# A change to a kernel

A Trainium2 kernel in Tile. Each change is traced through the code before it is run; then its result is given, and at the end why.

## The inputs

From the reference program:

~~~python
kernel_name = 'mk_gnn_preln_d1_gnn_r8_98e71b'
_drawn_inputs = setup_inputs
def setup_inputs(seed: int=0):
    np.random.seed(seed)
    _w = jnp.asarray
    def _rec_inputs():
        import jax
        import jax.numpy as jnp
        _gk = jax.random.key(seed)
        x = -0.0005121 + 1.001 * jax.random.normal(jax.random.fold_in(_gk, 1), (12500, 64), jnp.float32)
        _s = jax.random.randint(jax.random.fold_in(_gk, 2), (100000,), 0, 12500, jnp.int32)
        _d = jax.random.randint(jax.random.fold_in(_gk, 3), (100000,), 0, 12500, jnp.int32)
        _loop = jnp.arange(12500, dtype=jnp.int32)
        src = jnp.concatenate([_s, _d, _loop])
        dst = jnp.concatenate([_d, _s, _loop])
        _o = jnp.argsort(dst, stable=True)
        src = src[_o]
        dst = dst[_o]
        edge_weight1 = jax.random.uniform(jax.random.fold_in(_gk, 12), (212500, 1), jnp.float32, 0.0, 0.999999)
        return (x, src, dst, edge_weight1)
    x, src, dst, edge_weight1 = _rec_inputs()
    def _L0_gnn_setup():
        import jax, jax.numpy as jnp
        import numpy as np
        N_NODES = 6250
        N_EDGES = 100000
        NODE_NF = 64
        HIDDEN_NF = 128
        def _linear_params(key, fan_in, fan_out):
            kw, kb = jax.random.split(key)
            bound = 1.0 / np.sqrt(fan_in)
            W = jax.random.uniform(kw, (fan_in, fan_out), minval=-bound, maxval=bound, dtype=jnp.float32)
            b = jax.random.uniform(kb, (fan_out,), minval=-bound, maxval=bound, dtype=jnp.float32)
            return (W, b)
        key = jax.random.key(seed)
        ks = jax.random.split(key, 8)
        h = jax.random.normal(ks[0], (N_NODES, NODE_NF), dtype=jnp.float32)
        row = jax.random.randint(ks[1], (N_EDGES,), 0, N_NODES)
        col = jax.random.randint(ks[2], (N_EDGES,), 0, N_NODES)
        dist = jax.random.uniform(ks[3], (N_EDGES, 1), dtype=jnp.float32)
        eW1, eb1 = _linear_params(ks[4], 2 * NODE_NF + 1, HIDDEN_NF)
        eW2, eb2 = _linear_params(ks[5], HIDDEN_NF, HIDDEN_NF)
        nW1, nb1 = _linear_params(ks[6], HIDDEN_NF + NODE_NF, HIDDEN_NF)
        nW2, nb2 = _linear_params(ks[7], HIDDEN_NF, NODE_NF)
        return {'h': h, 'row': row, 'col': col, 'dist': dist, 'eW1': eW1, 'eb1': eb1, 'eW2': eW2, 'eb2': eb2, 'nW1': nW1, 'nb1': nb1, 'nW2': nW2, 'nb2': nb2}
    _L0_gnn_all = _L0_gnn_setup()
    _L0_gnn_in = {k: v for k, v in _L0_gnn_all.items() if k in ('eW1', 'eb1', 'eW2', 'eb2', 'nW1', 'nb1', 'nW2', 'nb2')}
    del _L0_gnn_all
    return {'x': x, 'src': src, 'dst': dst, 'edge_weight1': edge_weight1, 'L0_gnn_eW1': _L0_gnn_in['eW1'], 'L0_gnn_eb1': _L0_gnn_in['eb1'], 'L0_gnn_eW2': _L0_gnn_in['eW2'], 'L0_gnn_eb2': _L0_gnn_in['eb2'], 'L0_gnn_nW1': _L0_gnn_in['nW1'], 'L0_gnn_nb1': _L0_gnn_in['nb1'], 'L0_gnn_nW2': _L0_gnn_in['nW2'], 'L0_gnn_nb2': _L0_gnn_in['nb2']}
def setup_inputs(seed=0):
    import zlib
    import numpy as np
    out = dict(_drawn_inputs(seed))
    spreads = {}
    factors = {'edge_weight1': 43.543, 'L0_gnn_eb1': 2.706, 'L0_gnn_nb1': 4.602}
    for name, (base, spread) in spreads.items():
        noise = np.random.default_rng([zlib.crc32(name.encode()), seed]).standard_normal(out[name].shape)
        drawn = base * np.exp(spread * noise) if base else spread * noise
        out[name] = jnp.asarray(drawn.astype(out[name].dtype))
    for name, factor in factors.items():
        out[name] = (out[name] * factor).astype(out[name].dtype)
    return out
~~~

## The kernel

This version passes the check below. Parts that the changes do not touch are left out, as marked.

~~~python
import itertools
from contextlib import ExitStack
import concourse.bass as bass
import concourse.tile as tile
from concourse import mybir
from concourse._compat import with_exitstack
from concourse.masks import make_identity
F32 = mybir.dt.float32
F16 = mybir.dt.float16
BF16 = mybir.dt.bfloat16
I32 = mybir.dt.int32
AF = mybir.ActivationFunctionType
OP = mybir.AluOpType
AX = mybir.AxisListType
PSUM = bass.MemoryType.PSUM
DRAM = bass.MemoryType.DRAM
P = 128
L = 125
WL = 30
STEP = 15
SPAN = 7 * STEP + WL
FRONT = 16
FEW = 12
NQR = 4
BLK = 1024
QR = BLK // NQR
TB = BLK // P
PAIR = 2 * BLK
BEYOND = 20
G = 4
W = 144
EPS = 1e-5
LEVELS = [(1, 18, 0), (1, 32, 0), (2, 58, 32), (2, 79, 96), (2, 101, 96), (2, 123, 96), (2, 145, 96), (2, 165, 128)]
LEVELS += [(1, 184, 0), (1, 194, 32), (1, 202, 96), (1, 208, 128)]
ENDS = [P * sum(n for n, _, _ in LEVELS[: w + 1]) for w in range(len(LEVELS))]
SURE = [end - spare for end, (_, _, spare) in zip(ENDS, LEVELS)]
ROWS = ENDS[-1]
CAP = ROWS // P
FIRST = 4
ZP, ZB = 96, 5
FILL0, FILL_EACH, FILL_LATE = 22, 2, 8
AFTER = mybir.DependencyInfo(mybir.DependencyClass.Sync, mybir.DependencyReason.DATA)
def rows_of(ap, parts):
    return bass.AP(tensor=ap.tensor, offset=ap.offset, ap=[[0, parts], [1, ap.shape[-1]]])
@with_exitstack
def tile_gnn(ctx: ExitStack, tc: tile.TileContext, x, src, dst, ew, eW1, eb1, eW2, eb2, nW1, nb1, nW2, nb2, out):
    nc = tc.nc
    N, D = x.shape
    H = eW2.shape[0]
    E = src.shape[0]
    assert D == 64 and H == P and N % L == 0
    NB = N // L
    assert NB % G == 0 and NB <= P
    NP = -(-E // PAIR)
    LAST = E - (NP - 1) * PAIR
    PAD = PAIR - LAST
    assert LEVELS[-1][1] == -(-E // BLK) and PAD < BLK and PAD % FEW == 0 and (-PAD) % QR >= FEW
    const = ctx.enter_context(tc.tile_pool(name="const", bufs=1))
    dram = ctx.enter_context(tc.tile_pool(name="dram", bufs=1, space=DRAM))
    q = dram.tile([(NB * CAP + 1) * P, W], F32, name="q")
    zeros = const.tile([ZP, P * G * W // ZP], F32, name="zeros")
# ... lines 62 to 71 left out
    def fill(w, B, r):
        part = quads[B : B + ZB, r * G * W : min(r + P, ENDS[w]) * G * W].rearrange("b (r n) -> r b n", r=ZP)
        i = nc.scalar.dma_start(part, zeros[:, None, : part.shape[-1]].to_broadcast(list(part.shape))).ins
        for group in ("rows", "loads"):
            tc.declare_no_dep(i, group=group, reason="rows of ranks that lie before the empty slots")
        tc.add_to_no_dep_group(f"fills{w}", i)
        filled[w].append(i.name)
    def rows16(dma, to, of):
        for part in (slice(0, 112), slice(112, L)):
            dma(to[part], of[part])
    CH = 12
    NE, EARLY = 16, 30
    x_rows = x.rearrange("(l b) d -> l b d", b=NB)
    ident = const.tile([P, P], F32, name="ident")
    make_identity(nc, ident)
    identb = const.tile([P, P], BF16, name="identb")
    nc.vector.tensor_copy(identb, ident)
    part_i = const.tile([P, 1], I32, name="part_i")
    nc.gpsimd.iota(part_i, pattern=[[0, 1]], base=0, channel_multiplier=1)
    part = const.tile([P, 1], F32, name="part")
    nc.vector.tensor_copy(part, part_i)
    part1 = const.tile([P, 1], F32, name="part1")
    nc.vector.tensor_scalar(part1, part, 1.0, None, op0=OP.add)
    nodes_i = const.tile([P, L], I32, name="nodes_i")
    nc.gpsimd.iota(nodes_i, pattern=[[1, L]], base=1, channel_multiplier=0)
    ahead_i = const.tile([P, P], I32, name="ahead_i")
    nc.gpsimd.iota(ahead_i, pattern=[[1, P]], base=0, channel_multiplier=-1)
    early_i = const.tile([P, TB, TB], I32, name="early_i")
    nc.gpsimd.iota(early_i, pattern=[[1, TB], [-1, TB]], base=0, channel_multiplier=0)
    nodes1 = const.tile([P, L], F32, name="nodes1")
    nc.vector.tensor_copy(nodes1, nodes_i)
    w1 = const.tile([P, 2, H], F32, name="w1")
    w1n = const.tile([P, H], F32, name="w1n")
# ... lines 105 to 108 left out
    eb1b = const.tile([P, H], F32, name="eb1b")
    nc.gpsimd.dma_start(eb1b, rows_of(eb1, P))
    w1d = const.tile([P, H], F32, name="w1d")
    nc.gpsimd.dma_start(w1d, rows_of(eW1[2 * D : 2 * D + 1, :], P))
    w2 = const.tile([P, H], F32, name="w2")
    nc.gpsimd.dma_start(w2, eW2)
    w1g = const.tile([P, H], F32, name="w1g")
    nc.gpsimd.dma_start(w1g, nW1[D:, :])
    w2n = const.tile([P, D], F32, name="w2n")
    nc.gpsimd.dma_start(w2n, nW2)
    nb1c = const.tile([P, 1], F32, name="nb1c")
    nc.gpsimd.dma_start(nb1c, bass.AP(tensor=nb1.tensor, offset=nb1.offset, ap=[[1, P], [1, 1]]))
    b2r = const.tile([1, G, H], F32, name="b2r")
    nc.gpsimd.dma_start(b2r, bass.AP(tensor=eb2.tensor, offset=eb2.offset, ap=[[0, 1], [0, G], [1, H]]))
    eb2r = b2r[:, 0, :]
    nb2b = const.tile([P, D], F32, name="nb2b")
    nc.gpsimd.dma_start(nb2b, rows_of(nb2, P))
    same = const.tile([P, 1], F32, name="same")
    plus = const.tile([P, 1], F32, name="plus")
    nc.vector.tensor_scalar(plus, part, -15.5, 1.0 / 32, op0=OP.add, op1=OP.mult)
    nc.vector.tensor_scalar(plus, plus, float(3 * 2**22), None, op0=OP.add)
    nc.vector.tensor_scalar(plus, plus, -float(3 * 2**22), None, op0=OP.add)
    nc.vector.scalar_tensor_tensor(same, plus, -32.0, part, op0=OP.mult, op1=OP.add)
    nc.vector.tensor_scalar(plus, same, float(WL + 1), None, op0=OP.is_equal)
    nc.vector.scalar_tensor_tensor(same, plus, -1e6, same, op0=OP.mult, op1=OP.add)
    ones = const.tile([1, P], F32, name="ones")
    nc.vector.memset(ones, 1.0)
    before = const.tile([P, P], BF16, name="before")
    nc.vector.tensor_scalar(before, ahead_i, 0.0, float(G), op0=OP.is_gt, op1=OP.mult)
    rest = const.tile([P, P], BF16, name="rest")
    nc.vector.tensor_scalar(rest, ahead_i, 0.5, float(G), op0=OP.is_lt, op1=OP.mult)
    early = const.tile([P, TB, TB], F32, name="early")
    nc.vector.tensor_scalar(early, early_i, 0.0, float(G), op0=OP.is_gt, op1=OP.mult)
    bad = const.tile([P, 2], F32, name="bad")
    nc.vector.memset(bad, 0.0)
    ta = dram.tile([P * NB, H], F32, name="ta")
    tb = dram.tile([P * NB, H], F32, name="tb")
    dests = dram.tile([NP, NQR, 2, QR], BF16, name="dests")
    tb0 = dram.tile([FRONT + P * NE, H], F32, name="tb0")
    ta_buckets, tb_buckets = (t.rearrange("(l b) f -> l b f", b=NB) for t in (ta, tb))
    def product(s, hr, ps, tag, to):
        abs_ = []
        for a in range(2):
            half = slice(a * D, (a + 1) * D)
            ab = ps.tile([P, G // 2, H], F32, name="ab", tag=tag)
            for i in range(G // 2):
                nc.tensor.matmul(ab[:, i], hr[half, i, :], w1[half, s, :], start=True, stop=True)
            abs_.append(ab)
        for a in range(2):
            nc.scalar.copy(to.rearrange("l (i a) h -> l a i h", a=2)[:, a], abs_[a])
    hd = dram.tile([P, NB // 2, P], F32, name="hd")
    bkE = const.tile([P, 2 * TB, NP], F32, name="bkE")
    locE = const.tile([P, 2 * TB, NP], F32, name="locE")
    offE = const.tile([P, 2 * TB, NP], F32, name="offE")
    base_i = const.tile([1, NP], I32, name="base_i")
    NW = 3
    wins = [const.tile([P, 2, 2, H], F32, name=f"win{i}") for i in range(NW)]
    for win in wins:
        nc.vector.memset(win, 0.0)
    def extra_rows(dma):
        dma(tb0[:FRONT], zeros[:FRONT, :H])
        for win in wins:
            for i, row in enumerate((eW1[2 * D : 2 * D + 1, :], eb1)):
                of = bass.AP(tensor=row.tensor, offset=row.offset, ap=[[0, 2], [0, 2], [1, H]])
                for a in range(2):
                    dma(win[a * 32 + WL + i :: 64, :, a, :], of)
    out_rows = out.rearrange("(l b) d -> l b d", b=NB)
    def nodes_in(B, sb):
        b = B * G
        xr = sb.tile([L, G, D], F32, name="xr")
        rows16(nc.sync.dma_start, xr, x_rows[:, b : b + G, :])
        nc.gpsimd.tensor_tensor(xr, xr, nb2b[:L, None, :].to_broadcast([L, G, D]), op=OP.add)
        hr = sb.tile([P, G // 2, P], F32, name="hrn")
        nc.sync.dma_start(hr, hd[:, b // 2 : b // 2 + G // 2, :])
        return xr, hr
    def nodes(B, xr, hr, ps, sb, tag):
        b = B * G
        zs = sb.tile([P, 2, G // 2, L], F32, name="zs")
        z = [ps.tile([P, G // 2, L], F32, name="z", tag=tag) for _ in range(2)]
        for a in range(2):
            nc.tensor.matmul(z[a], w1g, aggT[:, b + a : b + G : 2, :], start=True, stop=False)
        for a in range(2):
            half = slice(a * D, (a + 1) * D)
            nc.tensor.matmul(z[a], w1n[half, :], hr[half, :, :L], start=False, stop=True)
        for a in range(2):
            nc.scalar.activation(zs[:, a], z[a], AF.Silu, bias=nb1c)
        yield
        o = ps.tile([L, G, D], F32, name="o", tag=tag)
        for t in range(G):
            nc.tensor.matmul(o[:, t, :], zs[:, t % 2, t // 2, :], w2n, start=True, stop=True)
        yield
        os_ = sb.tile([L, G, D], F32, name="os")
# ... lines 201 to 203 left out
    NQ = 4
    ld = ctx.enter_context(tc.tile_pool(name="ld", bufs=2))
    wk = ctx.enter_context(tc.tile_pool(name="wk", bufs=2))
    cnt = ctx.enter_context(tc.tile_pool(name="cnt", bufs=1))
    qsp = ctx.enter_context(tc.tile_pool(name="qs", bufs=8))
    top = ctx.enter_context(tc.tile_pool(name="to", bufs=4))
    with ExitStack() as work:
        mm = work.enter_context(tc.tile_pool(name="mm", bufs=4, space=PSUM))
        p2p = work.enter_context(tc.tile_pool(name="p2", bufs=2, space=PSUM))
        sgp = work.enter_context(tc.tile_pool(name="sg", bufs=1, space=PSUM))
        work.enter_context(
            tc.manual_schedule(
                engines={mybir.EngineType.PE, mybir.EngineType.DVE, mybir.EngineType.Activation, mybir.EngineType.SP}
            )
        )
        full = sgp.tile([P, NB], F32, name="full")
        nc.tensor.matmul(full, before, identb[:, :NB], start=True, stop=True)
        nc.vector.memset(full, -1.0)
        mine = cnt.tile([P, TB, NB], F32, name="mine")
        sums = []
        blk, lists = {}, {}
        nblocks = -(-E // BLK)
        needed = [min(w for w, (_, end, _) in enumerate(LEVELS) if s < end) for s in range(nblocks)]
        def load_rows(s):
            if s < nblocks:
                p, g = s // 2, s % 2
                if g == 0:
                    bc = ld.tile([P, 2, QR], BF16, name="bc")
                    lists[p] = [bc, None]
                bc, _ = lists[p]
                if g == 0 or p == 0:
                    m = 1 if p == 0 else 2
                    r = dests[p, 0, g]
                    of = bass.AP(tensor=r.tensor, offset=r.offset, ap=[[2 * QR, NQR], [0, 32], [1, m * QR]])
                    nc.sync.dma_start(bc[:, g : g + m].rearrange("p g e -> p (g e)"), of)
                blk[s] = [bc[:, g]]
        def windows(p):
            table, front, end = (tb, FRONT, NB * P) if 2 * p >= EARLY else (tb0, 0, NE * P)
            if p == 0:
                table, end = tb0[: FRONT + G * P], G * P
            assert 2 * p < EARLY or len(done_b) == NB // G
            at = nc.sync.value_load(base_i[:, p : p + 1], min_val=front, max_val=FRONT + end - SPAN)
            for a in range(NQR):
                rows = table[bass.ds(at - front, SPAN), :]
                of = [[H, WL], [NQR * STEP * H, 2], [1, H]]
                of = bass.AP(tensor=rows.tensor, offset=rows.offset + a * STEP * H, ap=of)
                nc.sync.dma_start(wins[p % NW][a * 32 : a * 32 + WL, :, a % 2, :], of)
        def load(s):
            if s < nblocks:
                p, g = s // 2, s % 2
                if g == 0:
                    if p != 1:
                        windows(p)
                    lists[p][1] = ld.tile([P, 2, QR], F32, name="pick")
                blk[s] += [wins[p % NW][:, g], lists[p][1][:, g]]
            if s:
                load_rows(s + 1)
        def weights(s):
            if s < nblocks:
                p, g = s // 2, s % 2
                pick = lists[p][1][:, g]
                e0 = s * BLK
                m = 1 if p == 0 or e0 + 2 * BLK > E else 2
                if m == 2 or e0 + BLK <= E:
                    of = bass.AP(tensor=ew.tensor, offset=ew.offset + e0, ap=[[QR, NQR], [BLK, m], [1, QR]])
                    nc.sync.dma_start(lists[p][1][WL::32, g : g + m, :], of)
                else:
                    for a in range(NQR):
                        m = min(QR, E - e0 - a * QR)
                        if m > 0:
                            of = bass.AP(tensor=ew.tensor, offset=ew.offset + e0 + a * QR, ap=[[m, 1], [1, m]])
                            nc.sync.dma_start(pick[a * 32 + WL : a * 32 + WL + 1, :m], of)
        def count(s):
            if s > 0:
                nc.tensor.matmul(full, rest, sums.pop(), start=False, stop=True, skip_group_check=True)
            if s < nblocks:
                bc, win, pick = blk[s]
                p, g = s // 2, s % 2
                whole = p > 0 and (2 * p + 2) * BLK <= E
                buckets = bkE[:, g * TB : (g + 1) * TB, p]
                oh = wk.tile([P, TB, NB], BF16, name="oh")
                nc.vector.tensor_tensor(
                    oh,
                    nodes1[:, None, :NB].to_broadcast([P, TB, NB]),
                    buckets[:, :, None].to_broadcast([P, TB, NB]),
                    op=OP.is_equal,
                )
                each = wk.tile([P, NB], BF16, name="each")
                with nc.allow_low_precision("whole numbers up to eight"):
                    nc.vector.tensor_reduce(each, oh.rearrange("p t b -> p b t"), AX.X, OP.add)
                sums.append(each)
            limits = [(SURE[w], OP.is_gt) for w in ready_at if s == ready_at[w]]
            closed = s > 0 and (s == nblocks or needed[s] != needed[s - 1])
            if closed:
                limits.append((SURE[needed[s - 1]], OP.is_lt))
            if s == nblocks:
                limits.append((ROWS, OP.is_gt))
            if limits:
                u = wk.tile([P, NB], F32, name="u")
                v = wk.tile([P, 1], F32, name="v")
            for limit, op in limits:
                nc.vector.tensor_scalar(u, full, float(G * limit - 1), None, op0=op)
                nc.vector.tensor_reduce(v, u, AX.X, OP.max)
                nc.vector.tensor_tensor(bad[:, 1:2], bad[:, 1:2], v, op=OP.add)
            if s == nblocks:
                return
            if closed and LEVELS[needed[s - 1]][2]:
                nc.vector.tensor_scalar(full, full, float(G * ENDS[needed[s - 1]] - 1), None, op0=OP.max)
            if not whole:
                nc.vector.tensor_scalar(pick, bc, same, plus, op0=OP.is_equal, op1=OP.add)
            elif g == 0:
                nc.vector.tensor_scalar(lists[p][1], lists[p][0], same, plus, op0=OP.is_equal, op1=OP.add)
            yield
            if g == 0 or not whole:
                weights(s)
            nc.tensor.matmul(full, before, each, start=False, stop=True, skip_group_check=True)
            if g == 0:
                assert p in scaled
                both = bkE[:, :, p].rearrange("p (g t) -> p g t", g=2)
                wide = [P, 2, TB, TB]
                eq = wk.tile(wide, F32, name="eq")
                nc.vector.tensor_tensor(
                    eq, both[:, :, :, None].to_broadcast(wide), both[:, :, None, :].to_broadcast(wide), op=OP.is_equal
                )
                nc.vector.tensor_tensor(eq, eq, early[:, None].to_broadcast(wide), op=OP.mult)
                pre = wk.tile([P, 2 * TB], F32, name="pre")
                nc.vector.tensor_reduce(pre.rearrange("p (g t) -> p g t", g=2), eq, AX.X, OP.add)
                nc.vector.tensor_tensor(offE[:, :, p], offE[:, :, p], pre, op=OP.add)
            yield
            nc.vector.tensor_tensor(mine, oh, full[:, None, :].to_broadcast([P, TB, NB]), op=OP.mult)
            rank = wk.tile([P, TB], F32, name="rank")
            nc.vector.tensor_reduce(rank, mine, AX.X, OP.add)
            to = top.tile([P, TB], I32, name="to")
            nc.vector.scalar_tensor_tensor(
                to, rank, float(G * ROWS - 1), offE[:, g * TB : (g + 1) * TB, p], op0=OP.min, op1=OP.add
            )
            blk[s].append(to)
            yield
        def send(s):
            p, g = s // 2, s % 2
            assert p in scaled
            _, win, pick, to = blk.pop(s)
            n = min(BLK, E - s * BLK)
            nt = -(-n // P)
            yield
            halves = [[sum(4 * i + 2 * a + t < nt for a in range(2)) for t in range(2)] for i in range(2)]
            qps = [mm.tile([P, 2, 2, H], F32, name="qp", tag="mm") for _ in range(2)]
            for t in range(2):
                for i, n_of in enumerate(halves):
                    if n_of[t]:
                        at = slice(64 * i, 64 * i + 64)
                        nc.tensor.matmul(
                            qps[i][:, t, : n_of[t]], pick[at, t * P : (t + 1) * P], win[at, : n_of[t]], start=True, stop=True
                        )
            parts = []
            for i, qp in enumerate(qps):
                qs = qsp.tile([P, 2, 2, W], F32, name="qs")
                same = [(slice(0, 2), 2)] if halves[i] == [2, 2] else [
                    (slice(t, t + 1), k) for t, k in enumerate(halves[i]) if k
                ]
                for ts, k in same:
                    nc.scalar.copy(qs[:, ts, :k, :H], qp[:, ts, :k, :])
                parts.append((i, same, qs))
            for i, same, qs in parts:
                places = locE[:, g * TB : (g + 1) * TB, p].rearrange("p (i a t) -> p i t a", a=2, i=2)
                for ts, k in same:
                    at = places[:, i, ts, :k]
                    nc.scalar.copy(qs[:, ts, :k, H:], at[:, :, :, None].to_broadcast(list(at.shape) + [W - H]))
                for a in range(2):
                    for t in range(2):
# ... lines 374 to 376 left out
                        k = min(P, n - j * P)
                        ins = nc.gpsimd.indirect_dma_start(
                            out=q[:],
                            out_offset=bass.IndirectOffsetOnAxis(ap=to[:k, j : j + 1], axis=0),
                            in_=qs[:k, t, a, :],
                            in_offset=None,
                        ).ins
                        tc.declare_no_dep(ins, group="rows", reason="each edge has a row of its own")
                        tc.declare_no_dep(ins, group="loads", reason="loaded ranks were full before")
                        for w in filled:
                            if s < ready_at[w]:
                                tc.declare_no_dep(ins, group=f"fills{w}", reason="ranks before the empty slots")
                            for zeroed in filled[w] if s >= ready_at[w] else []:
                                tc.add_manual_dep(ins, zeroed, AFTER)
                        tc.add_to_no_dep_group("rows", ins)
                        tc.add_to_no_dep_group(f"rows{needed[s]}", ins)
                        last_rows[s] = ins
                yield
        last_rows = {}
        def send_all(s0, s1):
            for s in range(s0, s1):
                load(s + 2)
                i, rest = divmod(s - FILL0, FILL_EACH)
                if rest == 0 and 0 <= i < len(fills):
                    fill(*fills[i])
                for j, _ in enumerate(itertools.zip_longest(count(s + 1), send(s))):
                    pending[needed[s]] -= j == PIECES - 1
                    yield
        batches = [(w, B, n) for w, (n, _, _) in enumerate(LEVELS) for B in range(NB // G)]
        steps = [(w, B, n, g) for w, B, n in batches for g in range(n)]
        PIECES = 1 + TB // G
        pending = [needed.count(w) for w in range(len(LEVELS))]
        batch, st = {}, {}
        most = max(n for _, _, n in batches)
        def fetch(i):
            if i >= len(batches):
# ... lines 413 to 415 left out
            while B not in done_a:
                next(feed)
            at = B * G * ROWS + G * (ENDS[c] - n * P)
            qt = ld2.tile([P, G * most, W], F32, name="qt")
            ins = nc.sync.dma_start(
                qt[:, : G * n, :].rearrange("p j w -> p (j w)"),
                q[at : at + G * n * P, :].rearrange("(p j) w -> p (j w)", p=P),
            ).ins
            for later in range(c + 1, len(LEVELS)):
                tc.declare_no_dep(ins, group=f"rows{later}", reason="these ranks were full before")
            tc.add_manual_dep(ins, last_rows[LEVELS[c][1] - 1].name, AFTER)
            tc.add_to_no_dep_group("loads", ins)
            a = ld2.tile([P, G, H], F32, name="a")
            nc.sync.dma_start(a, ta_buckets[:, B * G : B * G + G])
            batch[c, B] = [qt, a, None]
            if c == len(LEVELS) - 1:
                node_in[B] = nodes_in(B, ndp[0])
        def of(k):
            c, B, n, g = steps[k]
            return batch[c, B], [((g * G + t) % n * G + (g * G + t) // n, (g * G + t) // n) for t in range(G)]
        def s_lr(k):
            (qt, _, _), tiles = of(k)
            loc = qt.rearrange("p j w -> p (j w)").bitcast(BF16)
            lr = mm.tile([P, G, P], F32, name="lr", tag="mm")
            for t, (j, _) in enumerate(tiles):
                at = 2 * (j * W + H) + 1
                nc.tensor.matmul(lr[:L, t, :], loc[:, at : at + 1].to_broadcast([P, L]), identb, start=True, stop=True)
            st[k] = {"lr": lr}
        def s_one_t(k):
            oneT = wk.tile([L, G, P], F32, name="oneT")
            nc.vector.tensor_scalar(oneT, st[k].pop("lr")[:L], part1[:L, :], None, op0=OP.is_equal)
            st[k]["oneT"] = oneT
        def s_pt(k):
            (qt, a, _), tiles = of(k)
            oneT = st[k].pop("oneT")
            pt = mm.tile([P, G, P], F32, name="pt", tag="mm")
            for t, (j, _) in enumerate(tiles):
                nc.tensor.matmul(
                    pt[:, t, :], qt[:, j, :H], ident, is_transpose=True, start=t == 0, stop=False, skip_group_check=True
                )
            for b, same in itertools.groupby(range(G), lambda t: tiles[t][1]):
                same = list(same)
                cols = slice(same[0], same[-1] + 1)
                nc.tensor.matmul(
                    pt[:, cols, :], a[:L, b, :], oneT[:, cols, :], start=False, stop=True, skip_group_check=True
                )
            e1 = wk.tile([P, G, P], F32, name="e1")
            nc.scalar.activation(e1, pt, AF.Silu)
            st[k]["e1"] = e1
        def s_one(k):
            (qt, _, _), tiles = of(k)
            c, B, n, g = steps[k]
            wide = [P, G // n, n, L]
            loc = qt[:, : G * n, H : H + 1].rearrange("p (j b) w -> p b j w", b=G)
            one = wk.tile([P, G, L], F32, name="one")
            nc.vector.tensor_tensor(
                one.rearrange("p (b j) l -> p b j l", j=n),
                nodes1[:, None, None, :].to_broadcast(wide),
                loc[:, tiles[0][1] : tiles[0][1] + G // n].to_broadcast(wide),
                op=OP.is_equal,
            )
            st[k]["one"] = one
            if g == n - 1:
                fetch(c * (NB // G) + B + NQ)
        def s_bias(k):
            p2 = p2p.tile([P, G, H], F32, name="p2")
            nc.scalar.copy(p2, b2f)
            st[k]["p2"] = p2
        def s_p2(k):
            e1, p2 = st[k].pop("e1"), st[k].pop("p2")
            for t in range(G):
                nc.tensor.matmul(
                    p2[:, t, :], e1[:, t, :], w2, start=False, stop=t == G - 1, skip_group_check=True
                )
            e2 = wk.tile([P, G, H], F32, name="e2")
            nc.scalar.activation(e2, p2, AF.Silu)
            st[k]["e2"] = e2
        def s_seg(k):
            c, B, n, g = steps[k]
            item, tiles = of(k)
            if g == 0:
                item[2] = sgp.tile([P, G, L], F32, name="seg")
            e2, one = st[k].pop("e2"), st[k].pop("one")
            for t, (j, b) in enumerate(tiles):
                nc.tensor.matmul(item[2][:, b, :], e2[:, t, :], one[:, t, :], start=j < G, stop=j >= G * (n - 1))
        def s_add(k):
            c, B, n, g = steps[k]
            if g < n - 1:
                return
            v = aggT[:, B * G : B * G + G, :]
            seg = batch.pop((c, B))[2]
            if c == 0:
                nc.vector.tensor_copy(v, seg)
            else:
                nc.vector.tensor_tensor(v, v, seg, op=OP.add)
            if c == len(LEVELS) - 1:
                tails.append(nodes(B, *node_in.pop(B), mm, ndp[1], "mm"))
# ... lines 513 to 517 left out
        def norm(xs, n, early=False):
            xs = xs[:, :n, :]
            wide = [P, n, D]
            mean = fp.tile([P, NE], F32, name="mean")[:, :n]
            nc.vector.tensor_reduce(mean, xs, AX.X, OP.add)
            nc.vector.tensor_scalar(mean, mean, 1.0 / D, None, op0=OP.mult)
            cen = fp1.tile([P, NE, D], F32, name="cen")[:, :n]
            nc.vector.tensor_tensor(cen, xs, mean[:, :, None].to_broadcast(wide), op=OP.subtract)
            if early:
                nc.vector.tensor_tensor(xs, cen, cen, op=OP.mult)
            else:
                nc.scalar.activation(xs, cen, AF.Square)
            yield
            var = fp.tile([P, NE], F32, name="var")[:, :n]
            nc.vector.tensor_reduce(var, xs, AX.X, OP.add)
            nc.vector.tensor_scalar(var, var, 1.0 / D, EPS, op0=OP.mult, op1=OP.add)
            nc.scalar.activation(var, var, AF.Sqrt)
            yield
            nc.vector.reciprocal(var, var)
            nc.vector.scalar_tensor_tensor(xs, cen, 0.0, var[:, :, None].to_broadcast(wide), op0=OP.max, op1=OP.mult)
            yield
        def turned(xs, g):
            ht = mm.tile([P, G // 2, P], F32, name="ht", tag="mm")
            for i in range(G // 2):
                nc.tensor.transpose(
                    ht[:, i, :], xs[:, g + 2 * i : g + 2 * i + 2, :].rearrange("p j d -> p (j d)"), ident
                )
            hr = fp.tile([P, G // 2, P], F32, name="hr")
            nc.scalar.copy(hr, ht)
            return hr
        def first_rows(g):
            hr = turned(x0, g)
            yield
            got = fp.tile([P, G, H], F32, name="got")
            product(1, hr, mm, "mm", got)
            yield
            nc.scalar.dma_start(tb0[FRONT:].rearrange("(j p) f -> p j f", p=P)[:, g : g + G, :], got)
            yield
        def loaded(b0, n, xs):
            for part_ in (slice(0, 112), slice(112, L)):
                nc.sync.dma_start(xs[part_, :n, :], x_rows[part_, b0 : b0 + n, :])
            yield
        def normed(b0, n, xs):
            yield from norm(xs, n)
            yield
            ready.add(b0)
        def products(b0, g, xs):
# ... lines 565 to 568 left out
            rows_a = fp.tile([P, G, H], F32, name="rows_a")
# ... lines 570 to 574 left out
            got = fp.tile([P, G, H], F32, name="got")
# ... lines 576 to 580 left out
        def turns(todo, width):
            todo, doing = [x if type(x) is tuple else (None, x) for x in todo], []
            while todo or doing:
                if todo and len(doing) < width and (todo[0][0] is None or todo[0][0] in ready):
                    doing.append(todo.pop(0)[1])
                for d in list(doing):
                    if next(d, 0) == 0:
                        doing.remove(d)
                    else:
                        yield
        def destinations():
            far = lp.tile([NP, 1], F32, name="far")
            nc.vector.tensor_scalar(far, part[:NP], NP - 1.5, float(BEYOND), op0=OP.is_gt, op1=OP.mult)
            lim = lp.tile([NP, 1], F32, name="lim")
            nc.vector.tensor_scalar(lim, part[:NP], EARLY / 2 - 0.5, float((NB - NE) * P), op0=OP.is_gt, op1=OP.mult)
            nc.vector.tensor_scalar(lim, lim, float(NE * P - SPAN), None, op0=OP.add)
            low = lp.tile([NP, 1], F32, name="low")
            nc.vector.tensor_scalar(low, part[:NP], EARLY / 2 - 0.5, -float(FRONT), op0=OP.is_lt, op1=OP.mult)
            few = lp.tile([NP, 1], F32, name="few")
# ... lines 600 to 605 left out
            base = lp.tile([NP, 1], F32, name="base")
# ... lines 607 to 620 left out
            lot = mm.tile([1, NP], F32, name="lot", tag="mm")
# ... lines 622 to 624 left out
        def by_edges():
            for k0 in range(0, 2 * TB, 4):
                tr = mm.tile([P, 4, NP], F32, name="tr", tag="mm")
                for k in range(4):
                    nc.tensor.transpose(tr[:, k, :], sf[:, (k0 + k) * P : (k0 + k + 1) * P], ident[:NP, :NP])
                nc.scalar.add(srcE[:, k0 : k0 + 4, :], tr, float(NB + 1))
                yield
        def sources(p0, p1):
# ... lines 633 to 640 left out
            if p1 == NP:
                end = (nblocks - 1) % 2 * TB
                nt, k = divmod(E - (nblocks - 1) * BLK, P)
                over = lp.tile([P, 1], F32, name="over")
                nc.vector.tensor_scalar(over, part, k - 0.5, 1000.0, op0=OP.is_gt, op1=OP.mult)
                last_ = bkE[:, end + nt, NP - 1 : NP]
                nc.vector.tensor_tensor(last_, last_, over, op=OP.add)
                nc.vector.memset(bkE[:, end + nt + 1 : 2 * TB, NP - 1], 1000.0)
                yield
        def scale(p0, p1):
            v = bkE[:, :, p0:p1]
            q4 = lp.tile([P, 2 * TB, p1 - p0], F32, name="q4", tag=f"q4{p0}")
            nc.vector.tensor_scalar(q4, v, 0.5 - G / 2 - 1.0, 1.0 / G, op0=OP.add, op1=OP.mult)
            nc.vector.tensor_scalar(q4, q4, float(3 * 2**22), None, op0=OP.add)
            yield
            nc.vector.tensor_scalar(q4, q4, -float(3 * 2**22), None, op0=OP.add)
            nc.vector.scalar_tensor_tensor(offE[:, :, p0:p1], q4, float(ROWS * G - G), v, op0=OP.mult, op1=OP.add)
            scaled.update(range(p0, p1))
        def checks():
            ends = lp.tile([NP, 2, 2 * NQR], F32, name="ends")
            for i, (op, sign, limit) in enumerate(((OP.max, 1.0, WL - 0.5), (OP.min, -1.0, 0.5))):
                nc.vector.tensor_reduce(ends[:, i, :], fv, AX.X, op)
                nc.vector.tensor_tensor(ends[:, i, :], ends[:, i, :], lo, op=OP.subtract)
                nc.vector.tensor_scalar(ends[:, i, :], ends[:, i, :], sign, limit, op0=OP.mult, op1=OP.is_gt)
                yield
            nc.vector.tensor_reduce(bad[:NP, 0:1], ends.rearrange("p i g -> p (i g)"), AX.X, OP.max)
            yield
        def groups():
            starts = list(range(0, NB, CH))
            size = lambda b0: min(CH, NB - b0)
            of = [(b0, size(b0), xss[i % len(xss)]) for i, b0 in enumerate(starts)]
            todo = [loaded(*of[0]), loaded(*of[1]), normed(*of[0])]
            for i, b0 in enumerate(starts):
                if i + 2 < len(starts):
                    todo.append((b0, loaded(*of[i + 2])))
                todo += [(b0, products(b0, g, of[i][2])) for g in range(0, size(b0), G)]
                if i + 1 < len(starts):
                    todo.insert(len(todo) - size(b0) // G + 1, normed(*of[i + 1]))
            return todo
        done_a, done_b, ready, scaled = [], [], set(), set()
        feeding = ExitStack()
        fp = feeding.enter_context(tc.tile_pool(name="fp", bufs=3, side="right"))
        fp1 = feeding.enter_context(tc.tile_pool(name="fp1", bufs=1, side="right"))
        xss = [fp1.tile([P, CH, D], F32, name=f"xs{i}") for i in range(3)]
        for xs in xss:
            nc.gpsimd.memset(xs, 0.0)
        with tc.tile_pool(name="lists", bufs=1, side="right") as lp:
            x0 = lp.tile([P, NE, D], F32, name="x0")
            x0_rows = x[: NE * P, :].rearrange("(j p) d -> p j d", p=P)
            nc.sync.dma_start(x0[:, :G, :], x0_rows[:, :G, :])
            root = lp.tile([1, 1], F32, name="root")
            nc.scalar.activation(root, ones[:, :1], AF.Sqrt)
            srcR = lp.tile([NP, PAIR], I32, name="srcR")
            dstR = lp.tile([NP, PAIR], I32, name="dstR")
            f, sf = (lp.tile([NP, PAIR], F32, name=n) for n in ("f", "sf"))
            srcE = lp.tile([P, 2 * TB, NP], F32, name="srcE")
            fv = f.rearrange("p (g e) -> p g e", e=QR)
            lo = lp.tile([NP, 2 * NQR], F32, name="lo")
            steps15 = lp.tile([P, 2 * NQR], F32, name="steps15")
            nc.vector.tensor_scalar(steps15, nodes1[:, : 2 * NQR], 1.0, float(STEP), op0=OP.subtract, op1=OP.mult)
            rowsD = lp.tile([NP, NQR, 2, QR], BF16, name="rowsD")
            nc.vector.memset(srcR[96:NP, LAST:], N)
            vec = lambda v, lo_, n, m: bass.AP(tensor=v.tensor, offset=v.offset + lo_, ap=[[m, n], [1, m]])
            for to, v, queue in ((dstR, dst, nc.scalar), (srcR, src, nc.sync)):
                for p0, p1 in ((0, 96), (96, NP - 1)):
                    queue.dma_start(to[p0:p1, :], vec(v, p0 * PAIR, p1 - p0, PAIR))
                queue.dma_start(to[NP - 1 : NP, :LAST], vec(v, (NP - 1) * PAIR, 1, LAST))
            last = bass.AP(tensor=dst.tensor, offset=dst.offset + E - FEW, ap=[[PAD, 1], [0, PAD // FEW], [1, FEW]])
            nc.scalar.dma_start(dstR[NP - 1 : NP, LAST:].rearrange("p (r e) -> p r e", e=FEW), last)
            nc.sync.dma_start(x0[:, G:, :], x0_rows[:, G:, :])
            extra_rows(nc.sync.dma_start)
            near, far = norm(x0[:, :G, :], G, True), norm(x0[:, G:, :], NE - G)
            places, table = destinations(), first_rows(0)
            next(near)
# ... lines 715 to 734 left out
            for _ in range(2):
                list(todo.pop(0))
            sending = send_all(0, 2 * FIRST)
            feed = itertools.chain(far, *(first_rows(g) for g in range(G, NE, G)))
# ... lines 739 to 748 left out
        aggp = ctx.enter_context(tc.tile_pool(name="aggp", bufs=1))
        aggT = aggp.tile([P, NB, L], F32, name="aggT")
        b2f = aggp.tile([P, G, H], F32, name="b2f")
        for _ in range(2):
            p2 = p2p.tile([P, G, H], F32, name="p2")
            nc.tensor.matmul(p2, ones, b2r, start=True, stop=True)
            nc.scalar.copy(b2f, p2)
        ld2 = work.enter_context(tc.tile_pool(name="ld2", bufs=NQ))
        ndp = []
        pieces = send_all(2 * FIRST, nblocks)
        LEAD = 3 * PIECES
# ... lines 760 to 773 left out
        at = 0
        for k in range(first, len(steps) + 2):
            for s in turn:
                if s is None:
# ... lines 778 to 786 left out
                    for _ in range(2):
                        if not ndp and next(feed, 0) == 0:
                            feeding.close()
                            for name, bufs in (("nd_in", NQ + 2), ("nd", 2)):
                                ndp.append(work.enter_context(tc.tile_pool(name=name, bufs=bufs, side="right")))
# ... lines 792 to 800 left out
    flag_i = const.tile([1, 1], I32, name="flag_i")
    with tc.tile_pool(name="fl", bufs=1) as fl, tc.tile_pool(name="flp", bufs=1, space=PSUM) as flp:
        fp = flp.tile([1, P], F32, name="fp")
        s = fl.tile([P, 1], F32, name="s")
        nc.vector.tensor_tensor(s, bad[:, 0:1], bad[:, 1:2], op=OP.add)
        nc.tensor.transpose(fp, s, ident)
        m = fl.tile([1, 1], F32, name="m")
# ... lines 808 to 810 left out
    with tc.If(flag > 0):
        general_sums(tc, N, E, NB, H, src, dst, ew, ta, tb, aggT, w1d, eb1b, w2, ident, ones, eb2r, part)
        with tc.tile_pool(name="fin", bufs=2) as fin, tc.tile_pool(name="fps", bufs=4, space=PSUM) as fps:
# ... lines 814 to 816 left out
def general_sums(tc, N, E, NB, H, src, dst, ew, ta, tb, aggT, w1d, eb1b, w2, ident, ones, eb2r, part):
    nc = tc.nc
    NR = -(-(N + P) // P)
    ET = E // P
    with ExitStack() as ctx:
        gd = ctx.enter_context(tc.tile_pool(name="gd", bufs=1, space=DRAM))
        gc = ctx.enter_context(tc.tile_pool(name="gc", bufs=1))
        gw = ctx.enter_context(tc.tile_pool(name="gw", bufs=1))
        gp = ctx.enter_context(tc.tile_pool(name="gp", bufs=1, space=PSUM))
        sums = gd.tile([NR * P, H], F32, name="sums")
        zero = gc.tile([P, H], F32, name="zero")
# ... lines 828 to 831 left out
        diff = gc.tile([P, P], I32, name="diff")
        nc.gpsimd.iota(diff, pattern=[[1, P]], base=0, channel_multiplier=-1)
        before = gc.tile([P, P], F32, name="before")
        nc.vector.tensor_scalar(before, diff, 0.0, None, op0=OP.is_lt)
        spare = gc.tile([P, 1], F32, name="spare")
        nc.vector.tensor_scalar(spare, part, float(N), None, op0=OP.add)
        def tile_of(at, n):
            col = lambda v: v[bass.ds(at, n)].rearrange("(p o) -> p o", o=1)
            si = gw.tile([P, 1], I32, name="si")
            nc.sync.dma_start(si[:n], col(src))
            di = gw.tile([P, 1], I32, name="di")
            nc.sync.dma_start(di[:n], col(dst))
            w = gw.tile([P, 1], F32, name="w")
            nc.sync.dma_start(w[:n], ew[bass.ds(at, n), :])
            pre = gw.tile([P, H], F32, name="gpre")
            nc.vector.tensor_scalar(pre[:n], w1d[:n], w[:n], None, op0=OP.mult)
            nc.vector.tensor_tensor(pre[:n], pre[:n], eb1b[:n], op=OP.add)
            for k, (idx, table) in enumerate(((si, ta[:]), (di, tb[:]))):
                got = gw.tile([P, H], F32, name=f"got{k}")
# ... lines 851 to 857 left out
            sf = gw.tile([P, 1], F32, name="gsf")
            nc.vector.tensor_copy(sf[:n], si[:n])
            srow = gp.tile([P, P], F32, name="srow")
            nc.tensor.transpose(srow[:n, :n], sf[:n].to_broadcast([n, n]), ident[:n, :n])
            same = gw.tile([P, P], F32, name="same")
            nc.vector.tensor_tensor(same[:n, :n], srow[:n, :n], sf[:n].to_broadcast([n, n]), op=OP.is_equal)
            scr = gw.tile([P, P], F32, name="scr")
            nc.vector.tensor_tensor(scr[:n, :n], same[:n, :n], before[:n, :n], op=OP.mult)
            off = gw.tile([P, 1], F32, name="off")
            nc.vector.tensor_reduce(off[:n], scr[:n, :n], AX.X, OP.max)
            to = gw.tile([P, 1], F32, name="gto")
            nc.vector.tensor_tensor(to[:n], spare[:n], sf[:n], op=OP.subtract)
            nc.vector.tensor_tensor(to[:n], to[:n], off[:n], op=OP.mult)
            ti = gw.tile([P, 1], I32, name="gti")
            nc.vector.tensor_tensor(ti[:n], to[:n], sf[:n], op=OP.add)
            pt = gp.tile([P, P], F32, name="gpt")
            nc.tensor.transpose(pt[:, :n], pre[:n], ident[:n, :n])
            e1 = gw.tile([P, P], F32, name="ge1")
            nc.scalar.activation(e1[:, :n], pt[:, :n], AF.Silu)
            p2 = gp.tile([P, H], F32, name="gp2")
            nc.tensor.matmul(p2[:n], ones[:, :n], eb2r, start=True, stop=False)
            nc.tensor.matmul(p2[:n], e1[:, :n], w2, start=False, stop=True)
            e2 = gw.tile([P, H], F32, name="ge2")
            nc.scalar.activation(e2[:n], p2[:n], AF.Silu)
            ps = gp.tile([P, H], F32, name="gps")
            nc.tensor.matmul(ps[:n], same[:n, :n], e2[:n], start=True, stop=True)
            add = gw.tile([P, H], F32, name="gadd")
# ... lines 885 to 896 left out
        for b in range(NB):
            sb = gw.tile([L, H], F32, name="sb")
            nc.sync.dma_start(sb, sums[: NB * L, :].rearrange("(l b) d -> l b d", b=NB)[:, b, :])
            tp = gp.tile([P, L], F32, name="tp")
            nc.tensor.transpose(tp, sb, ident[:L, :L])
            nc.scalar.copy(aggT[:, b, :], tp)
_INS = [
# ... lines 904 to 906 left out
_OUTS = [((12500, 64), "float32")]
def kernel(**inputs):
# ... lines 909 to 915 left out
    for name in _INS:
        a = _np.ascontiguousarray(inputs[name])
        arrays[f"in_{name}_dram"] = a
        args.append(nc.dram_tensor(f"in_{name}_dram", a.shape, _mybir.dt.from_np(a.dtype), kind="ExternalInput").ap())
    for i, (shape, dtype) in enumerate(_OUTS):
        dt = _mybir.dt.from_np(_np.dtype(dtype))
        args.append(nc.dram_tensor(f"out_{i}_dram", shape, dt, kind="ExternalOutput").ap())
# ... lines 923 to 927 left out
~~~

## The check

Each version is built for the chip and then run in the instruction-level simulator with its race detector on. The run must end, and the outputs must be finite and agree with the reference within bounds. A version can fail by a data race, a semaphore race, a deadlock, NaN or inf, wrong values, a read of memory that it has not written, or a refusal by the build. The simulator fills memory that was never written with NaN and refuses most reads of bytes that still belong to an earlier tile. Tile gives a tile its slot at its first write; tiles of one tag take their slots in the order in which the code first writes them, while other ready work may be reordered; a deadlock over slots is found when the kernel is built.

## Change 1, to the kernel above

~~~diff
--- before.py
+++ after.py
@@ -208,17 +208,25 @@
     qsp = ctx.enter_context(tc.tile_pool(name="qs", bufs=8))
     top = ctx.enter_context(tc.tile_pool(name="to", bufs=4))
     with ExitStack() as work:
-        mm = work.enter_context(tc.tile_pool(name="mm", bufs=4, space=PSUM))
+        mm = work.enter_context(tc.tile_pool(name="mm", bufs=3, space=PSUM))
         p2p = work.enter_context(tc.tile_pool(name="p2", bufs=2, space=PSUM))
-        sgp = work.enter_context(tc.tile_pool(name="sg", bufs=1, space=PSUM))
+        sgp = work.enter_context(tc.tile_pool(name="sg", bufs=2, space=PSUM))
+        ctp = work.enter_context(tc.tile_pool(name="ct", bufs=1, space=PSUM))
         work.enter_context(
             tc.manual_schedule(
                 engines={mybir.EngineType.PE, mybir.EngineType.DVE, mybir.EngineType.Activation, mybir.EngineType.SP}
             )
         )
-        full = sgp.tile([P, NB], F32, name="full")
-        nc.tensor.matmul(full, before, identb[:, :NB], start=True, stop=True)
-        nc.vector.memset(full, -1.0)
+        counts = ctp.tile([P, P + G * P // 2], F32, name="counts")
+        full, places16 = counts[:, :NB], counts[:, P:].bitcast(BF16)
+        def apart(made, own, other):
+            here, there = ("PE", "DVE") if made.ins.engine == mybir.EngineType.PE else ("DVE", "PE")
+            tc.declare_no_dep(made.ins, group=other + there, reason="other columns of the bank")
+            tc.add_to_no_dep_group(own + here, made.ins)
+        of_counts = lambda made: apart(made, "counted", "placed")
+        of_places = lambda made: apart(made, "placed", "counted")
+        of_counts(nc.tensor.matmul(full, before, identb[:, :NB], start=True, stop=True))
+        of_counts(nc.vector.memset(full, -1.0))
         mine = cnt.tile([P, TB, NB], F32, name="mine")
         sums = []
         blk, lists = {}, {}
@@ -275,7 +283,7 @@
                             nc.sync.dma_start(pick[a * 32 + WL : a * 32 + WL + 1, :m], of)
         def count(s):
             if s > 0:
-                nc.tensor.matmul(full, rest, sums.pop(), start=False, stop=True, skip_group_check=True)
+                of_counts(nc.tensor.matmul(full, rest, sums.pop(), start=False, stop=True, skip_group_check=True))
             if s < nblocks:
                 bc, win, pick = blk[s]
                 p, g = s // 2, s % 2
@@ -302,13 +310,13 @@
                 u = wk.tile([P, NB], F32, name="u")
                 v = wk.tile([P, 1], F32, name="v")
             for limit, op in limits:
-                nc.vector.tensor_scalar(u, full, float(G * limit - 1), None, op0=op)
+                of_counts(nc.vector.tensor_scalar(u, full, float(G * limit - 1), None, op0=op))
                 nc.vector.tensor_reduce(v, u, AX.X, OP.max)
                 nc.vector.tensor_tensor(bad[:, 1:2], bad[:, 1:2], v, op=OP.add)
             if s == nblocks:
                 return
             if closed and LEVELS[needed[s - 1]][2]:
-                nc.vector.tensor_scalar(full, full, float(G * ENDS[needed[s - 1]] - 1), None, op0=OP.max)
+                of_counts(nc.vector.tensor_scalar(full, full, float(G * ENDS[needed[s - 1]] - 1), None, op0=OP.max))
             if not whole:
                 nc.vector.tensor_scalar(pick, bc, same, plus, op0=OP.is_equal, op1=OP.add)
             elif g == 0:
@@ -316,7 +324,7 @@
             yield
             if g == 0 or not whole:
                 weights(s)
-            nc.tensor.matmul(full, before, each, start=False, stop=True, skip_group_check=True)
+            of_counts(nc.tensor.matmul(full, before, each, start=False, stop=True, skip_group_check=True))
             if g == 0:
                 assert p in scaled
                 both = bkE[:, :, p].rearrange("p (g t) -> p g t", g=2)
@@ -330,7 +338,7 @@
                 nc.vector.tensor_reduce(pre.rearrange("p (g t) -> p g t", g=2), eq, AX.X, OP.add)
                 nc.vector.tensor_tensor(offE[:, :, p], offE[:, :, p], pre, op=OP.add)
             yield
-            nc.vector.tensor_tensor(mine, oh, full[:, None, :].to_broadcast([P, TB, NB]), op=OP.mult)
+            of_counts(nc.vector.tensor_tensor(mine, oh, full[:, None, :].to_broadcast([P, TB, NB]), op=OP.mult))
             rank = wk.tile([P, TB], F32, name="rank")
             nc.vector.tensor_reduce(rank, mine, AX.X, OP.add)
             to = top.tile([P, TB], I32, name="to")
@@ -436,14 +444,24 @@
         def s_lr(k):
             (qt, _, _), tiles = of(k)
             loc = qt.rearrange("p j w -> p (j w)").bitcast(BF16)
-            lr = mm.tile([P, G, P], F32, name="lr", tag="mm")
+            lr = places16.rearrange("p (t e) -> p t e", t=G)
             for t, (j, _) in enumerate(tiles):
                 at = 2 * (j * W + H) + 1
-                nc.tensor.matmul(lr[:L, t, :], loc[:, at : at + 1].to_broadcast([P, L]), identb, start=True, stop=True)
+                of_places(
+                    nc.tensor.matmul(
+                        lr[:L, t, :],
+                        loc[:, at : at + 1].to_broadcast([P, L]),
+                        identb,
+                        is_transpose=True,
+                        start=True,
+                        stop=True,
+                        skip_group_check=True,
+                    )
+                )
             st[k] = {"lr": lr}
         def s_one_t(k):
             oneT = wk.tile([L, G, P], F32, name="oneT")
-            nc.vector.tensor_scalar(oneT, st[k].pop("lr")[:L], part1[:L, :], None, op0=OP.is_equal)
+            of_places(nc.vector.tensor_scalar(oneT, st[k].pop("lr")[:L], part1[:L, :], None, op0=OP.is_equal))
             st[k]["oneT"] = oneT
         def s_pt(k):
             (qt, a, _), tiles = of(k)
@@ -688,8 +706,6 @@
             x0 = lp.tile([P, NE, D], F32, name="x0")
             x0_rows = x[: NE * P, :].rearrange("(j p) d -> p j d", p=P)
             nc.sync.dma_start(x0[:, :G, :], x0_rows[:, :G, :])
-            root = lp.tile([1, 1], F32, name="root")
-            nc.scalar.activation(root, ones[:, :1], AF.Sqrt)
             srcR = lp.tile([NP, PAIR], I32, name="srcR")
             dstR = lp.tile([NP, PAIR], I32, name="dstR")
             f, sf = (lp.tile([NP, PAIR], F32, name=n) for n in ("f", "sf"))
@@ -707,6 +723,8 @@
                 queue.dma_start(to[NP - 1 : NP, :LAST], vec(v, (NP - 1) * PAIR, 1, LAST))
             last = bass.AP(tensor=dst.tensor, offset=dst.offset + E - FEW, ap=[[PAD, 1], [0, PAD // FEW], [1, FEW]])
             nc.scalar.dma_start(dstR[NP - 1 : NP, LAST:].rearrange("p (r e) -> p r e", e=FEW), last)
+            root = lp.tile([1, 1], F32, name="root")
+            nc.scalar.activation(root, ones[:, :1], AF.Sqrt)
             nc.sync.dma_start(x0[:, G:, :], x0_rows[:, G:, :])
             extra_rows(nc.sync.dma_start)
             near, far = norm(x0[:, :G, :], G, True), norm(x0[:, G:, :], NE - G)
~~~

### Trace

1. The hunks, in order.
- Pools: `mm` goes from 4 to 3 PSUM slots, `sgp` from 1 to 2, and a new PSUM pool `ctp` has 1.
- `full` becomes columns 0..NB of a new tile `counts`; `places16` is a BF16 view of columns P onward of the same tile. `apart` removes PE-to-DVE dependencies between the "counted" and "placed" accesses. The first matmul and the memset of `full` are wrapped.
- `count`: two matmuls on `full` and three DVE accesses to it are wrapped in `of_counts`.
- `s_lr`: `lr` is now the fixed view `places16`, and the matmul becomes a transpose with BF16 output. It is wrapped in `of_places`, as is the DVE read in `s_one_t`.
- The `root` Sqrt moves behind the scalar-queue DMAs.

2. PSUM banks. Before: `mm` 4, `p2p` 2, `sgp` two tags (`full`, `seg`) of one slot each, total 8. After: `mm` 3, `p2p` 2, `sgp` one tag `seg` with 2 slots, `ctp` 1, total 8. `seg` is [128, 4, 125] fp32, 2000 bytes, one bank per slot. The sum equals the 8 banks of a partition, so it fits.

3. Layout of `counts`. The width is P + G·P/2 = 128 + 256 = 384 fp32, 1536 bytes, inside one 2 KiB bank. NB = 12500/125 = 100, so `full` takes bytes 0..400. `places16` takes bytes 512..1536, that is 512 BF16 = G·P, and slice t covers bytes 512+256t..768+256t. The bytes are disjoint, but the bank is the same. `full` spans 128 partitions and `lr[:L]` spans 125, so both touch all four quadrants.

4. Is the transpose legal? The input `loc` is BF16, `identb` is BF16, the output is BF16. The Trainium skill's page "PSUM — Partial Sum Buffer" states that transposes write the input dtype uncast, and that 2-byte pairs land correctly with unit step, even runs and a 4-byte-aligned start. Each run is 128 elements from byte 512+256t, which meets this. The stationary operand `loc[:, at : at + 1].to_broadcast([P, L])` is unchanged and gives output [125, 128]. `s_one_t` reads BF16 from PSUM as its one tensor input and writes fp32 to SBUF; `part1` is an SBUF pointer scalar. All four t slices are written on partitions :L before that read, so no unwritten bytes are read. No operand rule is broken on the printed lines.

5. What does `apart` remove? For `of_counts` on PE: no dependency on group "placedDVE", joins "countedPE". On DVE: no dependency on "placedPE", joins "countedDVE". For `of_places` on PE: no dependency on "countedDVE", joins "placedPE". On DVE: no dependency on "countedPE", joins "placedDVE". Kept are the pairs within one use: the `full` matmuls against the DVE reads of `full`, and the `lr` transposes against `s_one_t`, including the write-after-read between step k and step k+1. Removed are two cross pairs: a PE transpose into `places16` against a DVE access to `full`, and a PE matmul into `full` against the DVE read of `lr`.

6. Do the two uses run in the same stretch of the program? `pieces = send_all(2 * FIRST, nblocks)` is created just before the loop over `steps`, with `LEAD = 3 * PIECES` and `pending[needed[s]]`. The loop that pulls from `pieces` is left out. The printed lines force the interleaving: nblocks = ⌈212500/1024⌉ = 208, level 0 closes at block 18, and `fetch` carries `declare_no_dep(ins, group=f"rows{later}")` together with the group "loads" in `send`, which serve loads of early levels standing among the sends of later blocks. `pending` counts the blocks each level still awaits. So `count(s)` for s up to 208 stands between `s_lr` and `s_one_t` calls.

7. A middle trip by hand. In `count(s)`, PE runs `matmul(full, before, each, ...)`, then DVE runs `tensor_tensor(mine, oh, full...)`, which waits on that matmul. If the next PE access to the bank is an `s_lr(k)` transpose, its waits are the `qt` load and the previous `s_one_t(k-1)` read. Its wait on the `mine` read was in "countedDVE" and is removed. PE then writes bytes 512.. while DVE may be reading bytes 0..400 of the same bank and quadrants. The mirror case: `s_one_t(k)` reads `lr` on DVE, and the next `matmul(full, rest, sums.pop(), ...)` waits on the last DVE access to `full`, which lies earlier in the DVE queue, and no longer on `s_one_t(k)`. Another wait could cover a single instance by chance, for example `s_pt(k)` waiting on `oneT`, but the accesses alternate across about 200 blocks and hundreds of steps, and no printed line orders all of them.

8. Does "other columns of the bank" make this safe? The same PSUM page states that two engines on one bank and quadrant collide whether they touch the same bytes or disjoint columns, and that the guard has to be by bank and quadrant, not by address. The reason given in `apart` is therefore the case that page rules out. This is an unordered PE write against a DVE access in one bank, a bank conflict.

9. The written-bits of `full`. The first matmul with `start=True` sets the bits on columns 0..100, the memset seeds -1.0, and all later matmuls use `start=False` and depend on those bits. That page also states that a 2-byte transpose clears the bank's bits whatever its flag; `s_lr` passes `start=True` as well. After the first `s_lr`, the next `matmul(full, rest, ...)` or `matmul(full, before, ...)` finds the bits clear and overwrites the running counts. The ranks `to` become small, rows of `q` that are already full are written again, and the limit tests `is_lt` on `SURE` may set `bad`. If `bad` is set, `general_sums` recomputes `aggT` and could hide the wrong counts; that path is partly left out. Either way this shows later than step 7, in values or in a scatter onto used rows.

10. `mm` with 3 slots. `send` and `product` hold two "mm" tiles at once, `nodes` two `z` and then `o`, `s_pt` one; `lr` has left the pool, and it was a tile held across two stages. `z` is released by ACT activations written before the `yield`. `qps` are written and copied without a `yield` in between. The printed lines show no cycle over slots.

11. `seg` with two slots only loosens the wait between `s_seg` and `s_add`. `root` reads `ones`, written by an early memset, and nothing reads `root`; its move alters only ACT order.

12. Weighing. The build has space and legal operands. The first interleaving of `count` and `s_lr` or `s_one_t` brings a PE and a DVE access to the one bank of `counts` with their ordering declared away, and it recurs on many trips. The cleared written-bits corrupt `full` on every schedule, but their effect surfaces only afterwards. The forecast is a data race in the form of a PSUM bank conflict, with wrong values as the second possibility.

Verdict before the run: it fails with a data race (chance of passing: 7 in 100).

### Result

The version failed with a data race.

~~~text
PsumBankConflict: PSUM bank conflict (core 0): PE WRITE(counts_168) and the earlier DVE READ(counts_168) both use PSUM bank 7, partitions 0-31, and nothing orders them: the earlier instruction is DVE instruction #314 and engine PE is only synchronized with DVE instructions through #312.
Prior Instruction I-2501 : DVE TensorScalarPtr wait:S[PE_49]>=426 out=[dt.float32@oneT_2500_set:[[512, 125], [1, 512]]] in=[dt.bfloat16@counts_168_set+256:[[768, 125], [1, 512]], dt.float32@part1_74_set:[[1, 125], [1, 1]]] op0=AluOpType.is_equal reverse0=False op1=AluOpType.bypass reverse1=False apply_transpose=False is_tensor_scalar_addr=False is_scalar_tensor_tensor=False is_tensor_tensor_scan=False negate_second_output=False  update:S[DVE_49]++1
Current Instruction I-2503 :  PE Matmult wait:S[DVE_49]>=312 out=[dt.float32@counts_168_set:[[384, 128], [1, 100]]] in=[dt.bfloat16@each_2493_set:[[100, 128], [1, 100]], dt.bfloat16@before_116_set:[[128, 128], [1, 128]]] start_tensor_calc=False stop_tensor_calc=True tile_size=(128, 128) tile_position=(0, 0) ldweights=False  update:S[PE_49]++1
~~~

## Trying a fix

Step 7's mirror case holds: I-2501 (DVE #314) is the oneT read of counts_168, I-2503 the matmul of before and each, waiting only for DVE_49 >= 312. A repair that keeps the shared bank and the BF16 transposes must restore bank-wide ordering and, for step 9, carry the running counts without written-bits.

~~~diff
--- before.py
+++ after.py
@@ -220,12 +220,6 @@
         counts = ctp.tile([P, P + G * P // 2], F32, name="counts")
         full, places16 = counts[:, :NB], counts[:, P:].bitcast(BF16)
-        def apart(made, own, other):
-            here, there = ("PE", "DVE") if made.ins.engine == mybir.EngineType.PE else ("DVE", "PE")
-            tc.declare_no_dep(made.ins, group=other + there, reason="other columns of the bank")
-            tc.add_to_no_dep_group(own + here, made.ins)
-        of_counts = lambda made: apart(made, "counted", "placed")
-        of_places = lambda made: apart(made, "placed", "counted")
-        of_counts(nc.tensor.matmul(full, before, identb[:, :NB], start=True, stop=True))
-        of_counts(nc.vector.memset(full, -1.0))
+        counted = cnt.tile([P, NB], F32, name="counted")
+        nc.vector.memset(counted, -1.0)
         mine = cnt.tile([P, TB, NB], F32, name="mine")
         sums = []
@@ -284,5 +278,6 @@
         def count(s):
             if s > 0:
-                of_counts(nc.tensor.matmul(full, rest, sums.pop(), start=False, stop=True, skip_group_check=True))
+                nc.tensor.matmul(full, rest, sums.pop(), start=True, stop=True, skip_group_check=True)
+                nc.vector.tensor_tensor(counted, counted, full, op=OP.add)
             if s < nblocks:
                 bc, win, pick = blk[s]
@@ -308,8 +303,8 @@
                 limits.append((ROWS, OP.is_gt))
             if limits:
-                u = wk.tile([P, NB], F32, name="u")
+                u = mine[:, 0, :]
                 v = wk.tile([P, 1], F32, name="v")
             for limit, op in limits:
-                of_counts(nc.vector.tensor_scalar(u, full, float(G * limit - 1), None, op0=op))
+                nc.vector.tensor_scalar(u, counted, float(G * limit - 1), None, op0=op)
                 nc.vector.tensor_reduce(v, u, AX.X, OP.max)
                 nc.vector.tensor_tensor(bad[:, 1:2], bad[:, 1:2], v, op=OP.add)
@@ -317,5 +312,5 @@
                 return
             if closed and LEVELS[needed[s - 1]][2]:
-                of_counts(nc.vector.tensor_scalar(full, full, float(G * ENDS[needed[s - 1]] - 1), None, op0=OP.max))
+                nc.vector.tensor_scalar(counted, counted, float(G * ENDS[needed[s - 1]] - 1), None, op0=OP.max)
             if not whole:
                 nc.vector.tensor_scalar(pick, bc, same, plus, op0=OP.is_equal, op1=OP.add)
@@ -325,5 +320,5 @@
             if g == 0 or not whole:
                 weights(s)
-            of_counts(nc.tensor.matmul(full, before, each, start=False, stop=True, skip_group_check=True))
+            nc.tensor.matmul(full, before, each, start=True, stop=True, skip_group_check=True)
             if g == 0:
                 assert p in scaled
@@ -339,5 +334,6 @@
                 nc.vector.tensor_tensor(offE[:, :, p], offE[:, :, p], pre, op=OP.add)
             yield
-            of_counts(nc.vector.tensor_tensor(mine, oh, full[:, None, :].to_broadcast([P, TB, NB]), op=OP.mult))
+            nc.vector.tensor_tensor(counted, counted, full, op=OP.add)
+            nc.vector.tensor_tensor(mine, oh, counted[:, None, :].to_broadcast([P, TB, NB]), op=OP.mult)
             rank = wk.tile([P, TB], F32, name="rank")
             nc.vector.tensor_reduce(rank, mine, AX.X, OP.add)
@@ -448,19 +444,17 @@
             for t, (j, _) in enumerate(tiles):
                 at = 2 * (j * W + H) + 1
-                of_places(
-                    nc.tensor.matmul(
-                        lr[:L, t, :],
-                        loc[:, at : at + 1].to_broadcast([P, L]),
-                        identb,
-                        is_transpose=True,
-                        start=True,
-                        stop=True,
-                        skip_group_check=True,
-                    )
+                nc.tensor.matmul(
+                    lr[:L, t, :],
+                    loc[:, at : at + 1].to_broadcast([P, L]),
+                    identb,
+                    is_transpose=True,
+                    start=True,
+                    stop=True,
+                    skip_group_check=True,
                 )
             st[k] = {"lr": lr}
         def s_one_t(k):
             oneT = wk.tile([L, G, P], F32, name="oneT")
-            of_places(nc.vector.tensor_scalar(oneT, st[k].pop("lr")[:L], part1[:L, :], None, op0=OP.is_equal))
+            nc.vector.tensor_scalar(oneT, st[k].pop("lr")[:L], part1[:L, :], None, op0=OP.is_equal)
             st[k]["oneT"] = oneT
         def s_pt(k):
~~~

Without the exemptions, Tile orders every PE and DVE access to the bank of counts. Each matmul into full starts afresh, and counted keeps the exact whole-number sums in SBUF, so the transposes' cleared bits no longer matter. counted adds 400 bytes per partition, while dropping u's two slots frees 800. The main risk is left-out stage order: the single lr view must be read before the next s_lr, and mm has three slots. Chance of passing: 80 in 100.

The patched version passed the check.

The run confirms the patched version in the simulator; it was not run on a chip. The patch cures the fault: bank-wide ordering is back, and the sums in `counted` no longer rest on written-bits. It gives up the overlap that `apart` allowed between counting and placing, which the bank could not permit, and keeps the shared bank, the BF16 transposes and two `seg` slots. The new sums and the `u` view were not tested alone.

## Why change 1 failed

The deciding rule is in the Trainium skill, "PSUM — Partial Sum Buffer": two engines on one bank and quadrant collide even at disjoint columns. A chip would be harmed wherever the two overlap: `PSUM_COLLISION`, status 1004, and wrong data for the reader (not run).

In the original kernel `full` and `lr` were separate tiles in separate banks, with no dependency between them declared away. Change 1 put both in the bank of `counts`, and `apart` took away the wait of the matmul into `full` for the `oneT` read of `lr`.

The trace in hindsight. Steps 5 and 8 decided it, and they hold. Step 7 ran its mirror case with the `rest` matmul; the message names the `before` matmul, freed by the same declaration. Step 6 inferred the interleaving from printed lines because the driving loop is left out, and the message confirms it. The pass of the patched version settles that the build accepts the 8 banks, the BF16 transposes and `mm` with 3 slots, and that the one `lr` view gives right values. Step 9's corruption of `full` follows from the skill page but was not run alone: the patch removed its ground together with the missing order. Its `general_sums` remark rests on partly left-out lines.

To carry over. When a change puts two uses into one PSUM bank and declares accesses of two different engines independent because the columns differ, check the bank and quadrant: disjoint columns of one bank still need ordering wherever the accesses share a quadrant. Check also whether a `start=True` matmul or 2-byte transpose clears the written-bits of a sum accumulating in that bank.
